# A change to a kernel

A Trainium2 kernel in raw Bass. Each change is traced through the code before it is run; then its result is given, and at the end why.

## The inputs

From the reference program:

~~~python
kernel_name = 'mk_flamingo_gated_d4_seqx_r8_16d327'
~~~

The reference program's inputs, by name, type and shape:

~~~text
x: float32 [4, 512, 128]
ctx_1024: float32 [4, 77, 128]
mask_SxS2_bk0: bool [512, 77]
mask_BxS2_ik0: int32 [4, 77]
mask_BxS2_if1: int32 [4, 77]
g_xattn: float32 [4]
g_ffn: float32 [4]
L0_xattn_Wq: float32 [128, 128]
L0_xattn_bq: float32 [128]
L0_xattn_Wk: float32 [128, 128]
L0_xattn_bk: float32 [128]
L0_xattn_Wv: float32 [128, 128]
L0_xattn_bv: float32 [128]
L0_xattn_Wo: float32 [128, 128]
L0_xattn_bo: float32 [128]
L0_ffn_Win: float32 [128, 64]
L0_ffn_bin_: float32 [64]
L0_ffn_W1: float32 [64, 16]
L0_ffn_b1: float32 [64, 16]
L0_ffn_W2: float32 [64, 16]
L0_ffn_b2: float32 [64]
L0_ffn_Wout: float32 [64, 128]
L0_ffn_bout: float32 [128]
L1_xattn_Wq: float32 [128, 128]
L1_xattn_bq: float32 [128]
L1_xattn_Wk: float32 [128, 128]
L1_xattn_bk: float32 [128]
L1_xattn_Wv: float32 [128, 128]
L1_xattn_bv: float32 [128]
L1_xattn_Wo: float32 [128, 128]
L1_xattn_bo: float32 [128]
L1_xattn_w1: float32 [64, 3]
L1_xattn_b1: float32 [64]
L1_xattn_w2: float32 [64, 64]
L1_xattn_b2: float32 [64]
L1_xattn_w3: float32 [1, 64]
L1_xattn_b3: float32 [1]
L1_ffn_router_w: float32 [128, 4]
L1_ffn_router_b: float32 [4]
L1_ffn_w1: float32 [4, 128, 512]
L1_ffn_w3: float32 [4, 128, 512]
L1_ffn_w2: float32 [4, 512, 128]
L2_xattn_Wq: float32 [128, 128]
L2_xattn_bq: float32 [128]
L2_xattn_Wk: float32 [128, 128]
L2_xattn_bk: float32 [128]
L2_xattn_Wv: float32 [128, 128]
L2_xattn_bv: float32 [128]
L2_xattn_Wo: float32 [128, 128]
L2_xattn_bo: float32 [128]
L2_ffn_gate_w: float32 [8, 128]
L2_ffn_rms_w: float32 [128]
L2_ffn_W1: float32 [8, 352, 128]
L2_ffn_W2: float32 [8, 352, 128]
L2_ffn_W3: float32 [8, 128, 352]
L3_xattn_W: float32 [128, 128]
L3_xattn_diagonal: float32 [128]
L3_ffn_W_experts: float32 [8, 128, 128]
L3_ffn_b_experts: float32 [8, 128]
L3_ffn_W_router: float32 [8, 128]
L3_ffn_b_router: float32 [8]
~~~

## The kernel

This version passes the check below. Parts that the changes do not touch are left out, as marked.

~~~python
import math
from contextlib import ExitStack
from itertools import chain
import concourse.bass as bass
from concourse import mybir
F32 = mybir.dt.float32
F32R = mybir.dt.float32r
BF16 = mybir.dt.bfloat16
ALU = mybir.AluOpType
ACT = mybir.ActivationFunctionType
AX = mybir.AxisListType
P = 128
T = 4
N = P * T
# ... lines 15 to 22 left out
J = H // G
# ... lines 24 to 29 left out
LAYERS = 4
HALVES = LAYERS * STREAMS
LAG = 2
MOE1 = 4
F1 = 512
MOE2 = 8
F2 = 352
MOE3 = 8
EMAX = 8
QK = 96
LG = 16
M0, I0 = 64, 16
C0 = M0 * I0 // P
def kind(u):
    half, i = u
    return half + str(i // STREAMS)
# ... lines 46 to 64 left out
class Signal:
    def __init__(self, sem, seen, counts, name):
        self.sem, self.counts = sem, counts.setdefault(name, {})
        self.seen, self.total = seen.get(name, {}), 0
    def up(self, *key, by=1):
        self.total += by
        self.counts[key] = self.total
        return (self.sem, by)
    def at(self, *key):
        return (self.sem, self.seen[key] if self.seen else 1)
def build(nc, a, out, seen, counts):
    with ExitStack() as ctx:
        sems = []
        def sb(name, shape, dt=F32):
            return ctx.enter_context(nc.sbuf_tensor(name, shape, dt))
        def sig(name):
            s = ctx.enter_context(nc.semaphore(name))
            sems.append(s)
            return Signal(s, seen, counts, name)
# ... lines 84 to 91 stand in the diff
        ones_r = sb("ones_r", [2, P], F32R)
        onesb = sb("onesb", [1, P], BF16)
        minus_half = sb("minus_half", [P, T])
        gates_col = sb("gates_col", [P, 2, LAYERS])
# ... lines 96 to 113 left out
        f0_bias = sb("f0_bias", [P, 1])
        m1_router = sb("m1_router", [P, MOE1])
        m1_rb = sb("m1_rb", [1, MOE1])
        m1_w1 = [sb(f"m1_w1_{part}", [P, MOE1, F1], F32R) for part in ("hi", "lo")]
        m1_w3 = [sb(f"m1_w3_{part}", [P, MOE1, F1], F32R) for part in ("hi", "lo")]
        m1_w2 = sb("m1_w2", [P, MOE1, F1 // P, P])
        m2_router = sb("m2_router", [P, MOE2])
        m2_rms = sb("m2_rms", [P, 1])
        m2_w1 = [sb(f"m2_w1_{part}", [P, MOE2 * F2], F32R) for part in ("hi", "lo")]
        m2_w2 = [sb(f"m2_w2_{part}", [P, MOE2 * F2], F32R) for part in ("hi", "lo")]
# ... lines 124 to 131 stand in the diff
        VP = sb("VP", [S2, H, 32])
        lg = [sb(f"lg{s}", [P, T, LG]) for s in range(SIDES)]
        x = [sb(f"x{b}", [P, T, P]) for b in range(STREAMS)]
# ... lines 135 to 141 left out
        with ExitStack() as pro:
            def tmp(name, shape, dt=F32):
                return pro.enter_context(nc.sbuf_tensor(name, shape, dt))
# ... lines 145 to 158 left out
            nat3x = tmp("nat3x", [P, P])
            t_w1T = tmp("t_w1T", [3, 64])
            nat_t1 = tmp("nat_t1", [64, 3])
            nat_t2 = tmp("nat_t2", [64, 64])
            NCH = MOE2 * F2 // P
# ... lines 164 to 170 stand in the diff
            nat_r = tmp("nat_r", [MOE2, 2, P])
            nat_f0 = tmp("nat_f0", [C0, 4, P])
            nat_bin = tmp("nat_bin", [C0, M0 // C0])
            f0_wout = tmp("f0_wout", [M0, P])
            f0_b2 = tmp("f0_b2", [M0, 1])
            f0_bout = tmp("f0_bout", [P, 1])
            m8 = tmp("m8", [P, T, S2], mybir.dt.uint8)
            mf = spare[:, 0:T * S2].rearrange("p (t k) -> p t k", t=T)
            quad_b = tmp("quad_b", [P, 4, J])
            landed = {n: sig("landed_" + n) for n in ("small", "gates", "turn", "m2_w1", "m2_w2", "m2_w3", "m3", "m1", "rest", "mask", "f0", "rows")}
            zeroed = sig("zeroed")
            const = sig("const")
# ... lines 183 to 188 stand in the diff
                for src, dst in items:
                    k = src.shape[0]
                    if row and (width + k > 512):
                        groups.append((load, row))
                        row, width = [], 0
# ... lines 194 to 205 stand in the diff
                             (natwo[:], Wo[1][:])])
            grouped("turn", [(nat_t1[:], t_w1T[:]), (nat_t2[:], t_w2T[:]), (nat_r[:, 0, :], m2_router[:]),
                             (nat_r[:, 1, :], m3_router[:]), (nat_f0[:, 0, :], f0_cols[:, 0, :]),
                             (nat_f0[:, 3, :], f0_cols[:, 1, :]), (nat_f0[:, 2, :], f0_cols[:, 2, :])])
            last_turn = len(groups) - 1
            grouped("mask", [(mf[:, t, :], mask_k[:, t * P:(t + 1) * P]) for t in range(T)])
# ... lines 212 to 218 left out
            def _(sp):
                for i, n in enumerate(("Wq", "Wk", "Wv")):
                    sp.dma_start(nat1[i][:], a[f"L1_xattn_{n}"]).then_inc(*landed["turn"].up(by=16))
                sp.dma_start(nat3x[:], a["L3_xattn_W"]).then_inc(*landed["turn"].up(by=16))
                sp.dma_start(natwo[:], a["L1_xattn_Wo"]).then_inc(*landed["turn"].up(by=16))
                sp.dma_start(nat_t1[:], a["L1_xattn_w1"]).then_inc(*landed["turn"].up(by=16))
                sp.dma_start(nat_t2[:], a["L1_xattn_w2"]).then_inc(*landed["turn"].up(by=16))
                sp.dma_start(nat_r[:, 0, :], a["L2_ffn_gate_w"]).then_inc(*landed["turn"].up(by=16))
                sp.dma_start(nat_r[:, 1, :], a["L3_ffn_W_router"]).then_inc(*landed["turn"].up(by=16))
# ... lines 228 to 234 left out
                sp.dma_start(nat_bin[:], a["L0_ffn_bin_"].rearrange("(c m) -> c m", c=C0)) \
                    .then_inc(*landed["turn"].up("all", by=16))
                for l in (0, 2):
                    for n, w in (("Wq", Wq), ("Wk", Wk), ("Wv", Wv), ("Wo", Wo)):
                        sp.dma_start(w[l][:], a[f"L{l}_xattn_{n}"]).then_inc(*landed["small"].up(by=16))
                for l in range(3):
                    for row in (bo_f[0:1, l, :], bo_f[1:2, l, :]):
                        sp.dma_start(row, a[f"L{l}_xattn_bo"].rearrange("(o n) -> o n", o=1)) \
                            .then_inc(*landed["small"].up(by=16))
                    sp.dma_start(bv[:, l:l + 1], a[f"L{l}_xattn_bv"].rearrange("(n o) -> n o", o=1)) \
                        .then_inc(*landed["small"].up(by=16))
                for src, dst in ((a["L3_xattn_diagonal"], diag), (a["L1_xattn_b1"], t_b1), (a["L1_xattn_b2"], t_b2),
                                 (a["L0_ffn_b2"], f0_b2), (a["L0_ffn_bout"], f0_bout), (a["L2_ffn_rms_w"], m2_rms)):
                    sp.dma_start(dst[:], src.rearrange("(n o) -> n o", o=1)).then_inc(*landed["small"].up(by=16))
                sp.dma_start(t_w3[:], a["L1_xattn_w3"].rearrange("o n -> n o")).then_inc(*landed["small"].up(by=16))
                sp.dma_start(t_b3[:], a["L1_xattn_b3"].partition_broadcast(S2)).then_inc(*landed["small"].up(by=16))
                sp.dma_start(nat_in[:], a["L0_ffn_Win"]).then_inc(*landed["small"].up(by=16))
                sp.dma_start(f0_wout[:], a["L0_ffn_Wout"]).then_inc(*landed["small"].up(by=16))
# ... lines 253 to 260 stand in the diff
                    sp.dma_start(ctxn[b][:, 0:P], a["ctx_1024"][b]).then_inc(*in_ctx[b].up("all", by=16))
                    for i, n in enumerate(("mask_BxS2_ik0", "mask_BxS2_if1")):
                        sp.dma_start(mk_i[b][:, i:i + 1], a[n][b].rearrange("(k o) -> k o", o=1)).then_inc(*landed["rows"].up(by=16))
                        sp.dma_start(mr_i[b][:, i, :], a[n][b].rearrange("(o k) -> o k", o=1)).then_inc(*landed["rows"].up("all", by=16))
                for name in ("small", "rest", "gates"):
                    sp.wait_ge(*landed[name].at("all"))
            @block.scalar
            def _(act):
                act.dma_start(m8[:], a["mask_SxS2_bk0"].rearrange("(p t) k -> p t k", t=T)) \
                    .then_inc(*landed["mask"].up("all", by=16))
                act.dma_start(nat_m1[:], a["L2_ffn_W1"].rearrange("e n d -> (e n) d").rearrange("(c p) d -> p c d", p=P)) \
                    .then_inc(*landed["m2_w1"].up("all", by=16))
                act.dma_start(nat_m2[:], a["L2_ffn_W2"].rearrange("e n d -> (e n) d").rearrange("(c p) d -> p c d", p=P)) \
                    .then_inc(*landed["m2_w2"].up("all", by=16))
                act.dma_start(nat_e, a["L3_ffn_W_experts"].rearrange("e o i -> o e i")).then_inc(*landed["m3"].up("all", by=16))
# ... lines 276 to 283 stand in the diff
                    if i == first_turn:
                        act.wait_ge(*landed["m1"].at("all"))
# ... lines 286 to 291 stand in the diff
                    if i in split:
                        act.wait_ge(*turned.at(i))
                        for src, dst, at in row:
                            op = act.activation(dst[0], bank[i % 8][:, at:at + P], ACT.Copy)
                        op.then_inc(*keptA.up(i))
                    elif i % 2:
# ... lines 298 to 303 left out
            def _(pool):
# ... lines 305 to 308 left out
                pool.memset(onesb[:], 1.0).then_inc(*zeroed.up("all"))
                pool.wait_ge(*zeroed.at("all"))
                pool.affine_select(out=ident[:], in_=ident[:], compare_op=ALU.not_equal, fill=1.0, base=0,
                                   pattern=[[-1, P]], channel_multiplier=1).then_inc(*const.up("ident"))
                for c in range(C0):
                    pool.dma_start(f0_out[:, c, :],
                                 a["L0_ffn_Wout"][c * 8:c * 8 + 8, :].unsqueeze(1).to_broadcast([8, I0, P])) \
                        .then_inc(*landed["f0"].up("all", by=16))
# ... lines 317 to 326 left out
                pool.memset(pk[:], 0.0).then_inc(*zeroed.up("last"))
                pool.wait_ge(*zeroed.at("last"))
                pool.tensor_copy(KT[QK:QK + H, :, :], ident[QK:QK + H, QK:QK + H].unsqueeze(2).to_broadcast([H, H, S2])) \
# ... lines 330 to 336 stand in the diff
                dve.wait_ge(*landed["mask"].at("all"))
                dve.tensor_copy(mf[:], m8[:]).then_inc(*folded.up("mask8"))
                dve.wait_ge(*folded.at("mask8"))
                dve.tensor_scalar(mf[:], mf[:], -1.0, OFF, ALU.add, ALU.mult).then_inc(*folded.up("mask"))
                dve.wait_ge(*folded.at("mask"))
                dve.tensor_copy(mask_q[:], mf[:])
# ... lines 343 to 350 stand in the diff
                    if i == first_turn:
                        dve.wait_ge(*keptA.at("m1", m1_w1[0].name))
                        dve.tensor_tensor(m1_w1[1][:], raw_w1, m1_w1[0][:].bitcast(F32), ALU.subtract) \
                            .then_inc(*folded.up("m1"))
                        dve.wait_ge(*folded.at("m1"))
                    if i == first_turn:
                        dve.wait_ge(*landed["turn"].at("all"))
                        dve.tensor_copy(nat_b3[:], nat_b[:].unsqueeze(1).to_broadcast([3 * 2 * G, 3, 32])).then_inc(*folded.up("b3"))
# ... lines 359 to 363 left out
                        dve.tensor_tensor(nat_f0[:, 3, :], nat_f0[:, 3, :], nat_f0[:, 1, :], ALU.add).then_inc(*folded.up("b1"))
                    if i == m2_last:
# ... lines 366 to 368 left out
                        dve.wait_ge(*landed["small"].at("all"))
# ... lines 370 to 374 left out
                        dve.wait_ge(*landed["f0"].at("all"))
# ... lines 376 to 422 left out
            def _(pe):
                pe.wait_ge(*const.at("ident"))
                for i, (load, row) in enumerate(groups):
                    pe.wait_ge(*landed[load].at("all"))
# ... lines 427 to 440 left out
                pe.wait_ge(*landed["small"].at("all"))
# ... lines 442 to 448 left out
def main(nc, a, out, v):
    ctx, sb, sig, bank = v["ctx"], v["sb"], v["sig"], v["bank"]
    ident, identb = v["ident"], v["identb"]
    quad, hmask, ones, onesb, minus_half, gates_col = (v[n] for n in (
        "quad", "hmask", "ones", "onesb", "minus_half", "gates_col"))
    WqR, WkR, Wv, Wo, bo, ones_r, bcol, W3x, diag = (v[n] for n in (
        "WqR", "WkR", "Wv", "Wo", "bo", "ones_r", "bcol", "W3x", "diag"))
    t_w1b, t_b1, t_b2, t_w2T, t_w3, t_b3 = (v[n] for n in ("t_w1b", "t_b1", "t_b2", "t_w2T", "t_w3", "t_b3"))
    f0_in, f0_out, f0_cols, f0_bias = (v[n] for n in ("f0_in", "f0_out", "f0_cols", "f0_bias"))
    mask_q, mask_k = v["mask_q"], v["mask_k"]
# ... lines 459 to 465 stand in the diff
        return [sb(f"{name}{s}", shape, dt) for s in range(SIDES)]
    def each(name, shape, dt=F32):
        return [sb(f"{name}{b}", shape, dt) for b in range(STREAMS)]
# ... lines 469 to 471 left out
    xfa, xff = sb("xfa", [P, N]), two("xff", [P, N])
    xna, xnf = sb("xna", [P, T, P]), sb("xnf", [P, T, P])
    stats = {"A": [sb("stats_a", [P, T, 6])] * SIDES, "F": two("stats_f", [P, T, 6])}
    mv = {"A": [sb("mv_a", [P, T, 2])] * SIDES, "F": two("mv_f", [P, T, 2])}
    rstd = {"A": [sb("rstd_a", [P, 4, T])] * SIDES, "F": two("rstd_f", [P, 4, T])}
# ... lines 477 to 492 stand in the diff
    nm3 = sb("nm3", [P, T])
    Ksp = sb("Ksp", [QK, G, S2])
    qsum = sb("qsum", [P, G])
    NPT = 5
    PTs = sb("PTs", [P, NPT, N])
    PT = [PTs[:, i, :] for i in range(NPT)]
    Os = sb("Os", [P, 2, N])
    rden = sb("rden", [P, G, T, J])
    att = sb("att", [P, T, P])
# ... lines 502 to 508 stand in the diff
    Eq = room[:, 2 * N:2 * N + 3 * J * S2].rearrange("p (i w) -> p i w", i=3)
    Z = sb("Z", [P, 2, T, H])
# ... lines 511 to 516 left out
     x_turned, xf_ready, xf_high, xf_low, x_done) = (sig(n) for n in (
        "ctx_turned ctx_ready row_stats mean_var rstd_ready x_normal "
        "x_turned xf_ready xf_high xf_low x_done").split())
# ... lines 520 to 523 left out
    (block_psum, maxima, maxima_turned, maxima_ready, block_less_max,
     block_exp, block_squared, temp_vector, temp_psum, temp_scalar) = (sig(n) for n in (
        "block_psum maxima maxima_turned maxima_ready block_less_max "
        "block_exp block_squared temp_vector temp_psum temp_scalar").split())
    (scores_psum, probs_ready, out_psum, out_kept, out_turned, out_divided,
     att_turned, attT_ready, x1_parts, x2_relu, x3_inverse) = (sig(n) for n in (
# ... lines 530 to 538 stand in the diff
        "oT_ready result_psum stored").split())
    ov = out.rearrange("s (p t) d -> s p t d", t=T)
    MHA = ("A0", "A1", "A2")
    NS = T * G
    chunks = {"F1": [(e, i, o, m) for e in range(MOE1) for i, (o, m) in enumerate(pieces(F1))],
              "F2": [(e, i, o, m) for e in range(MOE2) for i, (o, m) in enumerate(pieces(F2))]}
    Q0 = 5
    S0 = Q0 + G
    S1 = S0 + NS
    RING = (1, 0, 2)
    TURN = (4, 5)
# ... lines 550 to 557 stand in the diff
        if k in MHA:
            return S1 + (13 if k == "A1" else 3)
        return {"F0": 5, "A3": 12}.get(k, 11)
# ... lines 561 to 569 stand in the diff
            block, after = (1.8, 0.8) if k == "A1" else (0.5, 0.6)
            return [1.0] * S0 + [block] * NS + [after] * (steps_pre(k) - S1) + [0.75] * steps_body(k) + [0.6] * steps_tail(k)
        return [1.0] * (steps_pre(k) + steps_body(k))
    def steps_f(u):
        return steps_body(kind(u)) + steps_tail(kind(u))
# ... lines 575 to 604 left out
        assert all(next(t, None) is None for t in tracks.values())
    with nc.Block() as block:
        @block.sync
        def _(sp):
# ... lines 609 to 613 left out
        def _(pool):
# ... lines 615 to 645 left out
        def _(act):
# ... lines 647 to 653 left out
            def pre(u):
# ... lines 655 to 660 left out
                for i in range(steps_pre(k)):
                    if k in MHA:
# ... lines 663 to 665 left out
                        if i == 3:
# ... lines 667 to 669 left out
                            for g in range(G):
                                act.activation(Ksp[:, g, :].bitcast(F32R), bank[0][0:QK, g * S2:(g + 1) * S2], ACT.Identity,
                                               bias=bcol[0:QK, l, 1, g:g + 1],
# ... lines 673 to 684 left out
                        if l == 1 and S0 + 2 <= i < S1 + 2:
# ... lines 686 to 692 left out
                            for j in range(0 if by_dve(n) else J):
                                op = act.activation(Eb[:, n % 3, j * S2:(j + 1) * S2],
                                                    bank[RING[(G + n) % 3]][:, j * S2:(j + 1) * S2], ACT.Exp, scale=ROOT,
                                                    bias=nms[:, t, g * J + j:g * J + j + 1],
                                                    accum_out=Z[:, 0, t, g * J + j:g * J + j + 1])
                            op.then_inc(*block_exp.up(u, n))
                        if i == S1 + 2:
                            act.wait_ge(*maxima_turned.at(u))
                            for g in range(G):
                                act.activation(Qs[QK:QK + H, g, :], bank[3][QK:QK + H, :], ACT.Copy).then_inc(*maxima_ready.up(u, g))
                        if i == S1 + 6:
                            act.wait_ge(*temp_psum.at(u, 0))
                            act.activation(hid[:, 0, :], bank[0][0:64, 0:H], ACT.Gelu, bias=t_b1[:, 0:1]).then_inc(*temp_scalar.up(u, 0))
                        if i == S1 + 8:
                            act.wait_ge(*temp_psum.at(u, 1))
                            act.activation(hid[:, 1, :], bank[1][0:64, 0:H], ACT.Gelu, bias=t_b2[:, 0:1]).then_inc(*temp_scalar.up(u, 1))
# ... lines 709 to 716 left out
                    elif k == "A3":
                        if i == 6:
                            act.wait_ge(*q_psum.at(u, 0))
                            act.activation(x1r[0], bank[0][:], ACT.Relu).then_inc(*q_high.up(u, 0))
                        if i == 11:
                            act.wait_ge(*maxima_turned.at(u))
# ... lines 723 to 737 stand in the diff
                l = int(k[1])
                if k in MHA:
                    for h in range(H):
# ... lines 741 to 745 left out
                        act.activation(PT[h % NPT][0:S2, :], bank[h % 2][0:S2, :], ACT.Exp,
                                       scale=invt[:, 2, h:h + 1] if l == 1 else ROOT,
                                       bias=mk[b][:, 2:3] if l == 2 else 0.0).then_inc(*probs_ready.up(u, h))
# ... lines 749 to 753 left out
                if k == "A3":
                    act.wait_ge(*scores_psum.at(u, 0))
                    act.activation(PT[0][0:S2, :], bank[0][0:S2, :], ACT.Exp, bias=mk[b][:, 3:4]).then_inc(*probs_ready.up(u, 0))
# ... lines 757 to 760 left out
                def room_in(n):
                    if n >= 3:
                        act.wait_ge(*ffn_psum.at(u, n - 3))
                    elif n == 0 and u[1]:
                        act.wait_ge(*last_use(("F", u[1] - 1)))
                if k == "F0":
                    for c in range(C0):
                        act.wait_ge(*chunk_psum.at(u, c))
                        room_in(c)
                        act.activation(hb[c % 3], bank[TURN[c % 2]][:], ACT.Relu, scale=f0_cols[:, 0, c:c + 1],
                                       bias=f0_cols[:, 1, c:c + 1]).then_inc(*chunk_act.up(u, c))
                        yield
                    yield
                if k in chunks:
                    for n, (e, i, o, m) in enumerate(chunks[k]):
                        act.wait_ge(*chunk_psum.at(u, n, "up"))
                        room_in(n)
                        act.activation(hb[n % 3][0:m, :], bank[TURN[0]][0:m, :], ACT.Tanh, scale=0.5).then_inc(*chunk_act.up(u, n))
                        yield
# ... lines 780 to 786 stand in the diff
                for i in range(steps_tail(k)):
                    if k in MHA and i == 0:
                        copy_out(u, G - 1)
# ... lines 790 to 798 stand in the diff
        @block.vector
        def _(dve):
            def divide(u, g):
# ... lines 802 to 807 left out
                dve.tensor_tensor(att[:, :, 32 * g:32 * g + 32].rearrange("p t (j d) -> p t j d", d=HD),
                                  turned[:, :, :, 0:HD], rden[:, g].unsqueeze(3).to_broadcast([P, T, J, HD]),
                                  ALU.mult).then_inc(*out_divided.up(u, g))
            def pre(u):
                half, s, k, b = u[0], side(u), kind(u), stream(u)
                l = int(k[1])
                def statistics():
                    if source(u) is None:
                        dve.wait_ge(*in_x[b].at("all"))
                    else:
                        dve.wait_ge(*x_done.at(source(u)))
# ... lines 819 to 824 left out
                def normalize():
# ... lines 826 to 829 left out
                    for t in range(T):
                        dve.tensor_scalar(xn[:, t, :], x[b][:, t, :], mv[half][s][:, t, 0:1], rstd[half][s][:, 1, t:t + 1],
                                          ALU.subtract, ALU.mult).then_inc(*x_normal.up(u, t))
                    if k == "F2":
                        for t in range(T):
                            dve.wait_ge(*x_normal.at(u, t))
                            dve.scalar_tensor_tensor(out=x[b][:, t, :], in0=xn[:, t, :], scalar=gates_col[:, 1, 2:3],
                                                     in1=x[b][:, t, :], op0=ALU.mult, op1=ALU.add).then_inc(*x_normal.up(u, t, "x"))
# ... lines 838 to 842 left out
                def two_largest(E):
# ... lines 844 to 846 left out
                    dve.tensor_copy(lg[s][:, :, 0:E], bank[6][:, 0:T * E].rearrange("p (t e) -> p t e", e=E)) \
                        .then_inc(*logits_vector.up(u, "logits"))
                    dve.wait_ge(*logits_vector.at(u, "logits"))
                    for t in range(T):
                        dve.max(top[:, t, :], lg[s][:, t, :]).then_inc(*logits_vector.up(u, "top", t))
                    dve.wait_ge(*logits_vector.at(u, "top", T - 1))
                    dve.tensor_tensor(gw[s][:, :, 0:E], lg[s][:, :, 0:E], top[:, :, 0:1].to_broadcast([P, T, E]),
                                      ALU.subtract).then_inc(*logits_less_max.up(u))
                    dve.memset(top[:, :, 2:8], PAD).then_inc(*logits_vector.up(u, "two"))
                    dve.wait_ge(*logits_vector.at(u, "two"))
                    for t in range(T):
                        dve.match_replace(chosen[:, t, :], in_to_replace=top[:, t, :], in_values=lg[s][:, t, :],
                                          imm_value=-PAD).then_inc(*logits_vector.up(u, "rep", t))
                    dve.wait_ge(*logits_vector.at(u, "rep", T - 1))
                    dve.tensor_tensor(chosen[:, :, 0:E], chosen[:, :, 0:E], lg[s][:, :, 0:E], ALU.not_equal) \
                        .then_inc(*logits_vector.up(u, "sel"))
                def weigh_experts(E):
                    dve.wait_ge(*gates_exp.at(u))
                    dve.wait_ge(*logits_vector.at(u, "sel"))
                    if k == "F3":
                        dve.tensor_reduce(gs[s][:, 0, :], gw[s][:, :, 0:E], AX.X, ALU.add).then_inc(*logits_vector.up(u, "sum"))
                        dve.wait_ge(*logits_vector.at(u, "sum"))
                    dve.tensor_tensor(gw[s][:, :, 0:E], gw[s][:, :, 0:E], chosen[:, :, 0:E], ALU.mult) \
                        .then_inc(*logits_vector.up(u, "kept"))
                    dve.wait_ge(*logits_vector.at(u, "kept"))
                    if k != "F3":
                        dve.tensor_reduce(gs[s][:, 0, :], gw[s][:, :, 0:E], AX.X, ALU.add).then_inc(*logits_vector.up(u, "sum"))
# ... lines 874 to 893 stand in the diff
                    if i == 2:
                        normalize()
                    if k in MHA:
                        if i == 4:
                            dve.wait_ge(*k_high.at(u, G - 1))
                            for g in range(G):
                                dve.scalar_tensor_tensor(out=Ksp[32:64, g, :], in0=bank[0][32:64, g * S2:(g + 1) * S2],
                                                         scalar=bcol[32:64, l, 1, g:g + 1], in1=Ksp[32:64, g, :],
                                                         op0=ALU.add, op1=ALU.subtract).then_inc(*k_low.up(u, g))
                        if i == 5:
                            dve.wait_ge(*v_psum.at(u))
                            dve.wait_ge(*masks_ready.at("all", b))
# ... lines 906 to 913 left out
                        if Q0 + 2 <= i < Q0 + 2 + G:
                            g = i - Q0 - 2
                            dve.wait_ge(*q_high.at(u, g))
                            dve.scalar_tensor_tensor(out=Qs[64:QK, g, :], in0=bank[RING[g % 3]][64:QK, :],
                                                     scalar=bcol[64:QK, l, 0, g:g + 1], in1=Qs[64:QK, g, :].bitcast(F32),
                                                     op0=ALU.add, op1=ALU.subtract).then_inc(*q_low.up(u, g))
# ... lines 920 to 950 left out
                        if i == S1 + 4:
# ... lines 952 to 960 left out
                            dve.tensor_scalar(zt[:], zt[:], 1.0 / S2, None, ALU.subtract).then_inc(*temp_vector.up(u, "z3"))
# ... lines 962 to 973 left out
                        if i == S1 + 12:
# ... lines 975 to 977 left out
                            dve.tensor_scalar(invt[:, 2, :], invt[:, 1, :], 0.5, None, ALU.mult).then_inc(*temp_vector.up(u, "invt"))
                    elif k == "A3":
                        if i == 5:
                            dve.wait_ge(*x2_relu.at(u))
                            dve.tensor_scalar(x2r[:], x2r[:], diag[:, 0:1], None, ALU.mult).then_inc(*x1_parts.up(u, "raw"))
                            dve.wait_ge(*x1_parts.at(u, "raw"))
                            dve.tensor_copy(x2p[:, 0, 0:S2], x2r[:]).then_inc(*x1_parts.up(u, "high"))
                            dve.wait_ge(*x1_parts.at(u, "high"))
                            dve.tensor_tensor(x2p[:, 1, 0:S2], x2r[:], x2p[:, 0, 0:S2].bitcast(F32), ALU.subtract) \
                                .then_inc(*q_low.up(u, 1))
                        if i == 7:
                            dve.wait_ge(*q_high.at(u, 0))
                            dve.scalar_tensor_tensor(out=x1r[1], in0=bank[0][:], scalar=0.0, in1=x1r[0].bitcast(F32),
                                                     op0=ALU.max, op1=ALU.subtract).then_inc(*x1_parts.up(u, "low"))
                        if i == 9:
                            dve.wait_ge(*block_psum.at(u, 0))
                            dve.tensor_reduce(nm3[:], bank[1][:, 0:T * S2E].rearrange("p (t k) -> p t k", k=S2E)[:, :, 0:S2], AX.X, ALU.max,
                                              negate=True).then_inc(*maxima.up(u, 0))
                    elif k in router:
# ... lines 997 to 1003 stand in the diff
                            weigh_experts(E)
                    yield
            def body(u):
                half, s, k, b = u[0], side(u), kind(u), stream(u)
                l = int(k[1])
                gate = gates_col[:, 0 if k[0] == "A" else 1, l:l + 1]
# ... lines 1010 to 1016 left out
                if k == "A3":
# ... lines 1018 to 1024 left out
                    dve.tensor_scalar(gs3[:, 1, :], gs3[:, 0, :], gate, None, ALU.mult).then_inc(*x3_inverse.up(u, "gate"))
# ... lines 1026 to 1031 left out
                    op.then_inc(*x_done.up(u))
# ... lines 1033 to 1037 left out
                def gated(e):
                    dve.wait_ge(*ffn_psum.at(u, "expert", e))
# ... lines 1040 to 1042 left out
                    op.then_inc(*x_done.up(*((u,) if e + 1 == router[k][2] else (u, e))))
                if k in chunks:
                    todo = chunks[k]
                    for n in range(len(todo) + LATE):
                        if n < len(todo):
# ... lines 1048 to 1050 left out
                            dve.scalar_tensor_tensor(out=h, in0=h, scalar=1.0, in1=bank[TURN[0]][0:m, :], op0=ALU.add, op1=ALU.mult) \
                                .then_inc(*chunk_silu.up(u, n))
                            dve.wait_ge(*chunk_silu.at(u, n))
                            dve.wait_ge(*chunk_psum.at(u, n))
                            dve.tensor_tensor(h, h, bank[TURN[1]][0:m, :], ALU.mult).then_inc(*chunk_ready.up(u, n))
                        if n >= LATE and ends_expert(k, n - LATE):
# ... lines 1057 to 1071 stand in the diff
                    if k in MHA and i == 2:
                        divide(u, G - 1)
                    if i == steps_tail(k) - 1:
                        l = int(k[1])
                        dve.wait_ge(*result_psum.at(u))
                        dve.scalar_tensor_tensor(out=x[b][:].rearrange("p t d -> p (t d)"), in0=bank[3 if half == "A" else 4][:],
                                                 scalar=gates_col[:, 0 if k[0] == "A" else 1, l:l + 1],
                                                 in1=x[b][:].rearrange("p t d -> p (t d)"), op0=ALU.mult, op1=ALU.add) \
                            .then_inc(*x_done.up(u))
# ... lines 1081 to 1083 left out
        def _(pe):
            reader = {}
# ... lines 1086 to 1096 left out
            def pre(u):
# ... lines 1098 to 1100 left out
                def transpose_x():
                    free(c)
                    for t in range(T):
                        pe.wait_ge(*(x_normal.at(u, t, "y") if k == "F2" else x_normal.at(u, t)))
                        pe.transpose(bank[c][:, t * P:(t + 1) * P], xn[:, t, :], ident[:]).then_inc(*x_turned.up(u, t))
                    reader[c] = (xf_ready, u)
                for i in range(steps_pre(k)):
# ... lines 1108 to 1209 left out
                    elif k in router:
                        w, b, E = router[k]
                        if i == 5:
                            free(c)
                            pe.wait_ge(*xf_ready.at(u))
                            if b is not None:
                                pe.matmul(bank[c][:, 0:T * E], ones[0:1, 0:P], b[0:1, None, :].to_broadcast([1, T, E]),
                                          start=True, stop=False)
                            for t in range(T):
                                op = pe.matmul(bank[c][:, t * E:(t + 1) * E], xf[:, t * P:(t + 1) * P], w[:],
                                               start=b is None, stop=b is None or t == T - 1)
                            op.then_inc(*logits_psum.up(u))
# ... lines 1222 to 1230 stand in the diff
            def body(u):
                half, s, k, y = u[0], side(u), kind(u), stream(u)
                l = int(k[1])
                if k in MHA:
# ... lines 1235 to 1305 left out
                if k in chunks:
# ... lines 1307 to 1311 left out
                    def down(n):
# ... lines 1313 to 1320 left out
                        op.then_inc(*ffn_psum.up(u, n))
# ... lines 1322 to 1324 left out
                    for n, (e, i, o, m) in enumerate(todo):
# ... lines 1326 to 1331 left out
                        if n == 0:
                            pe.wait_ge(*xf_low.at(u))
                        exact(bank[bu][0:m, :], wu, wul, xf_hi[s], xf_lo[s]).then_inc(*chunk_psum.up(u, n, "up"))
                        reader[bu] = (chunk_silu, u, n)
                        free(bg)
                        exact(bank[bg][0:m, :], wg, wgl, xf_hi[s], xf_lo[s]).then_inc(*chunk_psum.up(u, n))
# ... lines 1338 to 1341 left out
                    for n in range(len(todo) - LATE, len(todo)):
                        down(n)
                        if n + 1 == len(todo):
                            ffn_psum.counts[(u, "end")] = ffn_psum.counts[(u, n)]
                        yield
# ... lines 1347 to 1375 stand in the diff
                            op = pe.transpose(bank[4][:, t * P:(t + 1) * P], oT[:, t * P:(t + 1) * P], ident[:])
                        op.then_inc(*result_psum.up(u))
                        reader[4] = (x_done, u)
                    if k in MHA and i == 1:
# ... lines 1380 to 1387 left out
                    if k in MHA and i == 5:
# ... lines 1389 to 1394 left out
                        op.then_inc(*result_psum.up(u))
# ... lines 1396 to 1407 left out
def kernel(**inputs):
# ... lines 1409 to 1412 left out
    def program(seen, counts):
        nc = _bacc.Bacc("TRN2", target_bir_lowering=False, num_devices=1)
        arrays, args = {}, {}
        for name in _INS:
            arr = _np.ascontiguousarray(inputs[name])
            arrays[f"in_{name}_dram"] = arr
            args[name] = nc.dram_tensor(f"in_{name}_dram", arr.shape, _mybir.dt.from_np(arr.dtype),
                                        kind="ExternalInput").ap()
# ... lines 1421 to 1423 left out
    counts = {}
# ... lines 1425 to 1428 left out
~~~

## The check

Each version is built for the chip and then run in the instruction-level simulator with its race detector on. The run must end, and the outputs must be finite and agree with the reference within bounds. A version can fail by a data race, a semaphore race, a deadlock, NaN or inf, wrong values, a read of memory that it has not written, or a refusal by the build. The simulator fills memory that was never written with NaN and refuses most reads of bytes that still belong to an earlier tile.

## Change 1, to the kernel above

~~~diff
--- before.py
+++ after.py
@@ -84,8 +84,6 @@
         bank = [ctx.enter_context(nc.psum_tensor(f"bank{i}", [P, 512], F32)) for i in range(8)]
         ident = sb("ident", [P, P])
         identb = sb("identb", [P, P], BF16)
-        pick1 = sb("pick1", [2 * MOE1, MOE1], F32R)
-        pick2 = sb("pick2", [2 * MOE2, MOE2], F32R)
         quad = sb("quad", [P, 4, J])
         hmask = sb("hmask", [P, J])
         ones = sb("ones", [P, P])
@@ -124,8 +122,8 @@
         m2_w3 = sb("m2_w3", [P, MOE2, 3, P])
         m3_router = sb("m3_router", [P, MOE3])
         m3_rb = sb("m3_rb", [1, MOE3])
-        m3_w = sb("m3_w", [P, MOE3, P])
-        m3_b = sb("m3_b", [2 * MOE3, P])
+        m3_w = [sb(f"m3_w_{part}", [P, MOE3 * P], F32R) for part in ("hi", "lo")]
+        m3_b = sb("m3_b", [MOE3, P])
         mask_q = sb("mask_q", [P, T, S2], BF16)
         mask_k = sb("mask_k", [S2, N], BF16)
         KT = sb("KT", [QK + H, H, S2], F32R)
@@ -164,7 +162,7 @@
             early = m2_w3[:].rearrange("p e c d -> p (e c d)")
             raw_w1 = early[:, 0:MOE1 * F1].rearrange("p (e f) -> p e f", e=MOE1)
             nat_e = early[:, MOE1 * F1:MOE1 * F1 + MOE3 * P].rearrange("p (e f) -> p e f", e=MOE3)
-            raw_w3 = tmp("raw_w3", [P, MOE1, F1])[:]
+            raw_w3 = m1_w2[:].rearrange("p e c d -> p e (c d)")
             nat_m1 = tmp("nat_m1", [P, NCH, P])
             nat_m2 = tmp("nat_m2", [P, NCH, P])
             nat_m3 = tmp("nat_m3", [P, MOE2, F2])
@@ -183,6 +181,7 @@
             turned = sig("turned")
             keptA, keptD = sig("kept_act"), sig("kept_dve")
             folded = sig("folded")
+            m1_low = sig("m1_low")
             groups = []
             def grouped(load, items):
                 row, width = [], 0
@@ -194,12 +193,12 @@
                     row.append((src, dst, width))
                     width += k
                 groups.append((load, row))
-            def split_parts(load, nat, w):
-                grouped(load, [(nat[:, c, :], [part[:, c * P:(c + 1) * P] for part in w]) for c in range(NCH)])
-                return list(range(len(groups) - -(-NCH // 4), len(groups)))
+            def split_parts(load, nat, w, count=NCH):
+                grouped(load, [(nat[:, c, :], [part[:, c * P:(c + 1) * P] for part in w]) for c in range(count)])
+                return list(range(len(groups) - -(-count // 4), len(groups)))
             split = split_parts("m2_w1", nat_m1, m2_w1)
             split += split_parts("m2_w2", nat_m2, m2_w2)
-            grouped("m3", [(nat_e[:, e, :], m3_w[:, e, :]) for e in range(MOE3)])
+            split += split_parts("m3", nat_e, m3_w, MOE3)
             first_turn = len(groups)
             grouped("turn", [(nat1[0][:], Wq[1][:]), (nat1[1][:], Wk[1][:]), (nat1[2][:], Wv[1][:]), (nat3x[:], W3x[:])])
             grouped("turn", [(nat_b3[:].rearrange("r q c -> r (q c)"), bcol[0:QK].rearrange("p l i g -> p (l i g)")),
@@ -253,8 +252,7 @@
                 sp.dma_start(m1_router[:], a["L1_ffn_router_w"]).then_inc(*landed["small"].up(by=16))
                 sp.dma_start(m1_rb[:], a["L1_ffn_router_b"].rearrange("(o n) -> o n", o=1)).then_inc(*landed["small"].up(by=16))
                 sp.dma_start(m3_rb[:], a["L3_ffn_b_router"].rearrange("(o n) -> o n", o=1)).then_inc(*landed["small"].up(by=16))
-                sp.dma_start(m3_b[0:MOE3, :], a["L3_ffn_b_experts"]).then_inc(*landed["small"].up(by=16))
-                sp.dma_start(m3_b[MOE3:2 * MOE3, :], a["L3_ffn_b_experts"]).then_inc(*landed["small"].up("all", by=16))
+                sp.dma_start(m3_b[:], a["L3_ffn_b_experts"]).then_inc(*landed["small"].up("all", by=16))
                 xv = a["x"].rearrange("s (p t) d -> s p t d", t=T)
                 for b in range(STREAMS):
                     sp.dma_start(x[b][:], xv[b]).then_inc(*in_x[b].up("all", by=16))
@@ -276,8 +274,6 @@
                 act.dma_start(raw_w1, a["L1_ffn_w1"].rearrange("e d f -> d e f")).then_inc(*landed["m1"].up(by=16))
                 act.dma_start(raw_w3, a["L1_ffn_w3"].rearrange("e d f -> d e f")).then_inc(*landed["m1"].up("all", by=16))
                 act.dma_start(nat_m3[:], a["L2_ffn_W3"].rearrange("e m n -> m e n")).then_inc(*landed["m2_w3"].up("all", by=16))
-                act.dma_start(m1_w2[:], a["L1_ffn_w2"].rearrange("e (c p) d -> p e c d", p=P)) \
-                    .then_inc(*landed["rest"].up("all", by=16))
                 act.dma_start(graw[:, 0, :], a["g_xattn"].partition_broadcast(P)).then_inc(*landed["gates"].up(by=16))
                 act.dma_start(graw[:, 1, :], a["g_ffn"].partition_broadcast(P)).then_inc(*landed["gates"].up("all", by=16))
                 for i, (_, row) in enumerate(groups):
@@ -286,6 +282,9 @@
                         for raw, w in ((raw_w1, m1_w1), (raw_w3, m1_w3)):
                             act.activation(w[0][:], raw, ACT.Copy).then_inc(*keptA.up("m1", w[0].name))
                     if i == m2_last:
+                        act.wait_ge(*m1_low.at("m1_w3"))
+                        act.dma_start(m1_w2[:], a["L1_ffn_w2"].rearrange("e (c p) d -> p e c d", p=P)) \
+                            .then_inc(*landed["rest"].up("all", by=16))
                         act.wait_ge(*landed["gates"].at("all"))
                         act.activation(gates_col[:], graw[:], ACT.Tanh)
                         act.wait_ge(*folded.at("m1"))
@@ -330,7 +329,8 @@
                     .then_inc(*zeroed.up("heads"))
                 pool.wait_ge(*zeroed.at("heads"))
                 pool.wait_ge(*keptA.at("m1", m1_w3[0].name))
-                pool.tensor_tensor(m1_w3[1][:], raw_w3, m1_w3[0][:].bitcast(F32), ALU.subtract)
+                pool.tensor_tensor(m1_w3[1][:], raw_w3, m1_w3[0][:].bitcast(F32), ALU.subtract) \
+                    .then_inc(*m1_low.up("m1_w3"))
             @block.vector
             def _(dve):
                 dve.wait_ge(*zeroed.at("all"))
@@ -343,8 +343,6 @@
                 dve.wait_ge(*const.at("ident"))
                 dve.tensor_copy(identb[:], ident[:])
                 dve.tensor_copy(ones_r[:], ones[0:2, :])
-                for pick, e in ((pick1, MOE1), (pick2, MOE2)):
-                    dve.tensor_tensor(pick[:], ident[0:2 * e, 0:e], ident[0:2 * e, e:2 * e], ALU.add)
                 dve.wait_ge(*const.at("quad"))
                 dve.tensor_reduce(hmask[:], quad[:].rearrange("p q j -> p j q"), AX.X, ALU.add)
                 for i, (_, row) in enumerate(groups):
@@ -459,7 +457,6 @@
     router = {"F1": (v["m1_router"], v["m1_rb"], MOE1), "F2": (v["m2_router"], None, MOE2),
               "F3": (v["m3_router"], v["m3_rb"], MOE3)}
     KT, VP, lg, pk = (v[n] for n in ("KT", "VP", "lg", "pk"))
-    pick = {"F1": v["pick1"], "F2": v["pick2"], "F3": v["pick2"]}
     m1_w1, m1_w3, m1_w2, m2_w1, m2_w2, m2_w3, m2_rms, m3_w, m3_b = (v[n] for n in (
         "m1_w1", "m1_w3", "m1_w2", "m2_w1", "m2_w2", "m2_w3", "m2_rms", "m3_w", "m3_b"))
     def two(name, shape, dt=F32):
@@ -477,16 +474,15 @@
     Qs = sb("Qs", [P, G, N], F32R)
     x1r = (Qs[:, 0, :], Qs[:, 3, :])
     nmT3 = Qs[0:1, 1, :]
-    parts = two("parts", [P, 3, N], F32R)
+    parts = two("parts", [P, 2, N], F32R)
     xf_hi = [q[:, 0, :] for q in parts]
     xf_lo = [q[:, 1, :] for q in parts]
-    gT = [q[0:2 * EMAX, 2, :] for q in parts]
+    gT = [q[0:MOE3, :] for q in xff]
     nm = sb("nm", [P, T, H])
     ksum = sb("ksum", [P, G])
     top = sb("top", [P, T, 8])
     chosen = sb("chosen", [P, T, LG])
     gw = two("gw", [P, T, EMAX])
-    gp = two("gp", [P, T, 2 * EMAX])
     gs = two("gs", [P, 2, T])
     gs3 = sb("gs3", [P, 2, T])
     x2r = sb("x2r", [P, S2])
@@ -502,7 +498,6 @@
     attT = Os[:, 0, :]
     hb3 = sb("hb", [P, 3, N])
     hb = [hb3[:, i, :] for i in range(3)]
-    xw = hb[0:2]
     oT = hb[2]
     room = PTs[:].rearrange("p i n -> p (i n)")
     Eb = room[:, 0:3 * J * S2].rearrange("p (i w) -> p i w", i=3)
@@ -530,9 +525,9 @@
         "scores_psum probs_ready out_psum out_kept out_turned out_divided "
         "att_turned attT_ready x1_parts x2_relu x3_inverse").split())
     (logits_psum, logits_vector, logits_less_max, gates_exp, gates_turned,
-     gates_ready, share_psum, share_ready, share_used) = (sig(n) for n in (
+     gates_ready) = (sig(n) for n in (
         "logits_psum logits_vector logits_less_max gates_exp gates_turned "
-        "gates_ready share_psum share_ready share_used").split())
+        "gates_ready").split())
     (chunk_psum, chunk_act, chunk_silu, chunk_ready, ffn_psum,
      oT_ready, result_psum, stored) = (sig(n) for n in (
         "chunk_psum chunk_act chunk_silu chunk_ready ffn_psum "
@@ -550,8 +545,10 @@
     LATE = 2
     def ends_expert(k, n):
         return n + 1 == len(chunks[k]) or chunks[k][n + 1][0] > chunks[k][n][0]
+    E3 = 4
+    tiles = [(t, e) for t in range(T) for e in range(0, MOE3, E3)]
     def last_use(w):
-        return result_psum.at(w) if kind(w) in ("F0", "F3") else ffn_psum.at(w, "end")
+        return result_psum.at(w) if kind(w) == "F0" else ffn_psum.at(w, "end")
     def by_dve(n):
         return n % 2 == 1
     def steps_pre(k):
@@ -561,9 +558,9 @@
     def steps_body(k):
         if k in MHA:
             return H + 1
-        return {"A3": 3, "F0": C0 + 1, "F3": MOE3 + 1}.get(k) or len(chunks[k]) + LATE
+        return {"A3": 3, "F0": C0 + 1, "F3": len(tiles)}.get(k) or len(chunks[k]) + LATE
     def steps_tail(k):
-        return 7 if k in MHA else 2 if k in ("F0", "F3") else 0
+        return 7 if k in MHA else 2 if k == "F0" else 0
     def weights_a(u):
         k = kind(u)
         if k in MHA:
@@ -723,15 +720,16 @@
                             act.activation(nmT3, bank[2][0:1, :], ACT.Copy).then_inc(*maxima_ready.up(u))
                     elif k in router:
                         E = router[k][2]
-                        if i == 5 and k in chunks:
+                        if i == 5:
                             act.wait_ge(*xf_ready.at(u))
                             act.activation(xf_hi[s], xff[s][:], ACT.Copy).then_inc(*xf_high.up(u))
                         if i == 7:
                             act.wait_ge(*logits_less_max.at(u))
                             act.activation(gw[s][:, :, 0:E], gw[s][:, :, 0:E], ACT.Exp).then_inc(*gates_exp.up(u))
                         if i == 10 and k == "F3":
+                            act.wait_ge(*xf_low.at(u))
                             act.wait_ge(*gates_turned.at(u))
-                            act.activation(gT[s][0:2 * E, :], bank[6][0:2 * E, :], ACT.Copy).then_inc(*gates_ready.up(u))
+                            act.activation(gT[s], bank[6][0:E, :], ACT.Copy).then_inc(*gates_ready.up(u))
                     yield
             def body(u):
                 half, s, k, b = u[0], side(u), kind(u), stream(u)
@@ -780,7 +778,7 @@
                     for _ in range(LATE):
                         yield
                 if k == "F3":
-                    for _ in range(MOE3 + 1):
+                    for _ in tiles:
                         yield
             def tail(u):
                 k = kind(u)
@@ -790,9 +788,9 @@
                     if k in MHA and i == 4:
                         act.wait_ge(*att_turned.at(u))
                         act.activation(attT, bank[2][:], ACT.Copy).then_inc(*attT_ready.up(u))
-                    if k[0] == "F" and i == 0:
+                    if k == "F0" and i == 0:
                         act.wait_ge(*ffn_psum.at(u, "end"))
-                        act.activation(oT, bank[7][:], ACT.Identity, bias=f0_bias[:, 0:1] if k == "F0" else 0.0) \
+                        act.activation(oT, bank[7][:], ACT.Identity, bias=f0_bias[:, 0:1]) \
                             .then_inc(*oT_ready.up(u))
                     yield
             run(pre, body, tail)
@@ -874,20 +872,12 @@
                         dve.wait_ge(*logits_vector.at(u, "sum"))
                     dve.reciprocal(gs[s][:, 1, :], gs[s][:, 0, :]).then_inc(*logits_vector.up(u, "inv"))
                     dve.wait_ge(*logits_vector.at(u, "inv"))
-                    if k in chunks:
-                        dve.tensor_scalar(gs[s][:, 1, :], gs[s][:, 1, :], gates_col[:, 1, int(k[1]):int(k[1]) + 1], 0.5, ALU.mult, ALU.mult) \
-                            .then_inc(*logits_vector.up(u, "gated"))
-                        dve.wait_ge(*logits_vector.at(u, "gated"))
+                    dve.tensor_scalar(gs[s][:, 1, :], gs[s][:, 1, :], gates_col[:, 1, int(k[1]):int(k[1]) + 1],
+                                      0.5 if k in chunks else 1.0, ALU.mult, ALU.mult).then_inc(*logits_vector.up(u, "gated"))
+                    dve.wait_ge(*logits_vector.at(u, "gated"))
                     dve.tensor_tensor(gw[s][:, :, 0:E], gw[s][:, :, 0:E],
                                       gs[s][:, 1, :].unsqueeze(2).to_broadcast([P, T, E]), ALU.mult) \
                         .then_inc(*logits_vector.up(u, "whole"))
-                    if k in chunks:
-                        return
-                    dve.wait_ge(*logits_vector.at(u, "whole"))
-                    dve.tensor_copy(gp[s][:, :, 0:E].bitcast(F32R), gw[s][:, :, 0:E]).then_inc(*logits_vector.up(u, "high"))
-                    dve.wait_ge(*logits_vector.at(u, "high"))
-                    dve.tensor_tensor(gp[s][:, :, E:2 * E], gw[s][:, :, 0:E], gp[s][:, :, 0:E], ALU.subtract) \
-                        .then_inc(*logits_vector.up(u, "gates"))
                 for i in range(steps_pre(k)):
                     if i == 0:
                         statistics()
@@ -997,7 +987,7 @@
                         E = router[k][2]
                         if i == 6:
                             two_largest(E)
-                            if k in chunks:
+                            if True:
                                 dve.wait_ge(*xf_high.at(u))
                                 dve.tensor_tensor(xf_lo[s], xff[s][:], xf_hi[s].bitcast(F32), ALU.subtract).then_inc(*xf_low.up(u))
                         if i == 8:
@@ -1057,15 +1047,20 @@
                             gated(todo[n - LATE][0])
                         yield
                 if k == "F3":
-                    for e in range(MOE3):
-                        dve.wait_ge(*share_psum.at(u, e))
-                        if e >= 2:
-                            dve.wait_ge(*ffn_psum.at(u, e - 2))
-                        elif e == 0:
-                            dve.wait_ge(*last_use(("F", u[1] - 1)))
-                        dve.tensor_tensor(xw[e % 2], xff[s][:], bank[TURN[e % 2]][:], ALU.mult).then_inc(*share_used.up(u, e))
+                    dve.wait_ge(*ffn_psum.at(u, "bias"))
+                    dve.tensor_tensor(x[b][:].rearrange("p t d -> p (t d)"), bank[7][:],
+                                      x[b][:].rearrange("p t d -> p (t d)"), ALU.add).then_inc(*x_done.up(u, "bias"))
+                    dve.wait_ge(*x_done.at(u, "bias"))
+                    for n, (t, e) in enumerate(tiles):
+                        dve.wait_ge(*chunk_psum.at(u, n))
+                        for j in range(E3):
+                            if e + j:
+                                dve.wait_ge(*x_done.at(u, t, e + j - 1))
+                            dve.scalar_tensor_tensor(out=x[b][:, t, :], in0=bank[TURN[n % 2]][:, j * P:(j + 1) * P],
+                                                     scalar=gw[s][:, t, e + j:e + j + 1], in1=x[b][:, t, :],
+                                                     op0=ALU.mult, op1=ALU.add).then_inc(*x_done.up(u, t, e + j))
                         yield
-                    yield
+                    x_done.counts[(u,)] = x_done.counts[(u, T - 1, MOE3 - 1)]
             def tail(u):
                 half, s, k, b = u[0], side(u), kind(u), stream(u)
                 for i in range(steps_tail(k)):
@@ -1222,9 +1217,9 @@
                             reader[c] = (logits_vector, u, "logits")
                         if i == 9 and k == "F3":
                             free(c)
-                            pe.wait_ge(*logits_vector.at(u, "gates"))
+                            pe.wait_ge(*logits_vector.at(u, "whole"))
                             for t in range(T):
-                                op = pe.transpose(bank[c][0:2 * E, t * P:(t + 1) * P], gp[s][:, t, 0:2 * E], ident[:])
+                                op = pe.transpose(bank[c][0:E, t * P:(t + 1) * P], gw[s][:, t, 0:E], ident[:])
                             op.then_inc(*gates_turned.up(u))
                             reader[c] = (gates_ready, u)
                     yield
@@ -1347,29 +1342,26 @@
                 if k == "F3":
                     pe.wait_ge(*gates_ready.at(u))
                     free(7)
-                    pe.matmul(bank[7][:], m3_b[:], gT[s].bitcast(F32), start=True, stop=False)
-                    for e in range(MOE3):
-                        d = TURN[e % 2]
+                    for t in range(T):
+                        op = pe.matmul(bank[7][:, t * P:(t + 1) * P], gT[s][:, t * P:(t + 1) * P], m3_b[:], start=t == 0, stop=t == T - 1)
+                    op.then_inc(*ffn_psum.up(u, "bias"))
+                    reader[7] = (x_done, u, "bias")
+                    pe.wait_ge(*xf_low.at(u))
+                    for n, (t, e) in enumerate(tiles):
+                        d = TURN[n % 2]
                         free(d)
-                        pe.matmul(bank[d][:], pick[k][:, e:e + 1].to_broadcast([2 * MOE3, P]), gT[s], start=True, stop=True) \
-                            .then_inc(*share_psum.up(u, e))
-                        reader[d] = (share_used, u, e)
-                        if e:
-                            pe.wait_ge(*share_used.at(u, e - 1))
-                            pe.matmul(bank[7][:], m3_w[:, e - 1, :], xw[(e - 1) % 2], start=False, stop=False) \
-                                .then_inc(*ffn_psum.up(u, e - 1))
+                        for xp, wp in ((xf_lo, 0), (xf_hi, 1), (xf_hi, 0)):
+                            op = pe.matmul(bank[d][:], xp[s][:, t * P:(t + 1) * P], m3_w[wp][:, e * P:(e + E3) * P],
+                                           start=xp is xf_lo, stop=xp is xf_hi and wp == 0)
+                        op.then_inc(*chunk_psum.up(u, n))
+                        reader[d] = (x_done, u, t, e + E3 - 1)
                         yield
-                    pe.wait_ge(*share_used.at(u, MOE3 - 1))
-                    pe.matmul(bank[7][:], m3_w[:, MOE3 - 1, :], xw[(MOE3 - 1) % 2], start=False, stop=True) \
-                        .then_inc(*ffn_psum.up(u, MOE3 - 1))
-                    ffn_psum.counts[(u, "end")] = ffn_psum.counts[(u, MOE3 - 1)]
-                    reader[7] = (oT_ready, u)
-                    yield
+                    ffn_psum.counts[(u, "end")] = ffn_psum.counts[(u, "bias")]
             def tail(u):
                 k = kind(u)
                 l = int(k[1])
                 for i in range(steps_tail(k)):
-                    if k[0] == "F" and i == 1:
+                    if k == "F0" and i == 1:
                         free(4)
                         pe.wait_ge(*oT_ready.at(u))
                         for t in range(T):
~~~

### Trace

1. The hunks in order.
 - `pick1` and `pick2` go.
 - `m3_w` becomes two F32R tensors [128, 1024]; `m3_b` shrinks to 8 rows.
 - `raw_w3` becomes a view of `m1_w2`.
 - A signal `m1_low` is added.
 - `split_parts` takes a count, and the m3 groups join `split`.
 - One `m3_b` DMA goes, and the "all" key moves to the other.
 - The `m1_w2` DMA moves to `m2_last` behind `m1_low`; the pool subtraction increments it.
 - `parts` shrinks to 2 planes, and `gT` becomes rows 0:8 of `xff`.
 - `gp`, `xw` and three share signals go.
 - `tiles`, `last_use`, and step counts change.
 - ACT makes `xf_hi` for F3 too, and writes `gT` after `xf_low`.
 - The F0 tail alone stays.
 - DVE folds the gate into `gw`, adds a bias from bank 7, then accumulates 32 products from banks 4 and 5.
 - PE transposes `gw`, does four bias matmuls, then three matmuls per tile.

2. Does the alias of `raw_w3` lose bytes? The view of [128,4,4,128] as [128,4,512] matches. The first DMA into it is covered by `act.wait_ge(*landed["m1"].at("all"))`. Readers are ACT's copy into `m1_w3[0]` and the pool's subtraction. The pool waits for `keptA.at("m1", m1_w3[0].name)`, which ACT raises on its read's completion, and raises `m1_low` on its own completion. ACT waits for that before the new DMA. Both reads therefore precede the overwrite, and `sp` still waits for `landed["rest"]`.

3. Can that new wait form a cycle? ACT raises "m1" at `first_turn`, and the new wait is at `m2_last`, whose definition is left out. The passing code has `act.wait_ge(*folded.at("m1"))` in that same `m2_last` block, and DVE raises `folded` "m1" only after ACT's `first_turn` copy. An `m2_last` before `first_turn` would have hung already, so ACT has issued both copies by then. The printed pool waits before the subtraction are on `zeroed` and `keptA`. Lines 317 to 326 of the pool are not visible.

4. Group arithmetic: NCH = 8*352/128 = 22, so six groups each for m2_w1 and m2_w2, indices 0-5 and 6-11. For m3, count 8 gives two groups, 12 and 13, so `first_turn` is 14 as before. Group 12 holds e 0..3 at offsets 0,128,256,384; group 13 holds e 4..7. ACT writes `dst[0]`, and the low half is made on the existing DVE split path, whose lines are not printed. `nat_e[:, e, :]` is [o, i], transposed to [i, o] in columns e*128+o.

5. Space: `m3_w` grows by 4096 bytes per partition, `parts` falls by 2*2048, `gp` by 512, the picks by 48. In the prologue the 8192-byte `raw_w3` goes. Neither peak grows.

6. Does `gT` overwrite rows 0:8 of `xff` while someone still reads them? Readers in F3 are the router matmuls on PE, ACT's `xf_hi` copy and DVE's `xf_lo` subtraction. The ACT write waits for `xf_low`, whose producer waited for `xf_high`. It also waits for `gates_turned`, on transposes PE issued after the router matmuls; the Trainium skill's TensorE page says matmuls start and complete in program order. All three readers are done. The old DVE `xw` products that read `xff` in the body are gone.

7. Does the next user of that side overwrite `gT` before the bias matmuls read it? The new `xff` contents come from PE's `transpose_x`, announced by `x_turned`. Those are issued after the body of the earlier same-side unit in the two-sided scheme, so PE order puts the bias reads first. The schedule lines are left out, but `xf_hi` in F1 and F2 leans on the same spacing; for F3 the tile matmuls on `parts` are covered by the same order.

8. The gate transposes: `gw[s][:, t, 0:8]` is [128,8] into `bank[c][0:8, ...]`, with `free(c)` waiting for DVE's copy of the logits. PE now waits for "whole", which `weigh_experts` still raises. Key "gates" has no other printed waiter. `gs` is multiplied by a [P,1] pointer and the immediate 1.0 for F3, both legal, followed by a wait for "gated".

9. Bias: lhsT is `gT[:, t*128:...]` [8,128] F32, rhs `m3_b` [8,128] F32, both starting at partition 0, output [tokens, d]. Only t = 0 has start. The PSUM page of the Trainium skill says `first_mm` clears the whole bank's bits, and a later matmul onto clear bits overwrites; the four column ranges are disjoint, so each holds its own product. DVE waits for `ffn_psum` "bias", which is on t = 3, after the other three.

10. Tiles: 4 t times e in (0, 4) gives 8. First n=0: t=0, e=0, bank 4; PE has waited for `xf_low`. Flags: `xp is xf_lo` is true only for the first matmul, and stop only for the third. The products lo*hi, hi*lo, hi*hi are all F32R with 512 columns, one bank. n=2 (t=1, e=0) takes bank 4 again: `free` waits for reader (x_done, u, 0, 3), the last of tile 0's four DVE reads. n=7: t=3, e=4, bank 5, reader key (u,3,7).

11. DVE: tile 0, j=0 has e+j = 0 and relies on the preceding "bias" wait. j=1 waits for (u,0,0). Tile 1, e=4, j=0 waits for (u,0,3). Tile 7 ends with (u,3,7). Every update of `x[b][:, t, :]` waits for the one before, as the VectorE page's warning on same-engine reads requires. `gw` as scalar is ordered through "whole", the PE transpose, `gates_ready` and "bias". One PSUM input per instruction, all starting at partition 0.

12. Are the trailing count assignments run? `x_done.counts[(u,)]` follows the last yield; the final `assert all(next(t, None) is None ...)` drains generators, and an exhausted body runs its last line. The value equals the last of the in-order DVE increments. `x_done.at(u)` for the store hence covers all 33 updates. `ffn_psum` "end" is set likewise.

13. Do step counts agree? `steps_body` F3 is 8; ACT yields over `tiles`, DVE and PE yield once per tile: 8 each. The tail is 0. `steps_pre` is 11, so i == 10 is reached. PE step n needs DVE step n-2, DVE step n needs PE step n: no loop.

14. `hb` is no longer used by F3, and F3 units come last, so dropping the DVE wait on `last_use` leaves no unprotected buffer. F0's tail keeps `oT_ready`.

15. Values: x gains gate*w_e*(W_e x + b_e) summed over experts, with the gate folded into `gw` for both terms, matching the former tail's scaled addition. No fault was found. The riskiest access is `gT` laid over `xff`, closed by `act.wait_ge(*xf_low.at(u))` and the `gates_turned` wait. The forecast is a pass, with remaining doubt in the unprinted schedule and pool lines.

Verdict before the run: it passes the check (chance of passing: 86 in 100).

### Result

The version passed the check. It also gave the right result on a Trainium2 chip.

## Why change 1 passed

A near version failed with a data race:

~~~text
RaceCondition: Single-core race (core 0)
READ(x0) without proper synchronization with prior op WRITE(x0) which is DVE instruction #1882, but this READ is only synchronized with DVE instructions through #1881.
Prior Instruction I-6261 : DVE TensorScalarPtr wait:S[chunk_psum]>=353 out=[dt.float32@x0_set:[[512, 128], [1, 128]]] in=[dt.float32@bank4_set:[[512, 128], [1, 128]], dt.float32@gw0_set:[[32, 128], [1, 1]], dt.float32@x0_set:[[512, 128], [1, 128]]] op0=AluOpType.mult reverse0=False op1=AluOpType.add reverse1=False apply_transpose=False is_tensor_scalar_addr=False is_scalar_tensor_tensor=True is_tensor_tensor_scan=False negate_second_output=False 
[cut]
~~~

From that version to this one:

~~~diff
--- before.py
+++ after.py
@@ -1055,9 +1055,11 @@
                         dve.wait_ge(*chunk_psum.at(u, n))
                         for j in range(E3):
-                            op = dve.scalar_tensor_tensor(out=x[b][:, t, :], in0=bank[TURN[n % 2]][:, j * P:(j + 1) * P],
-                                                          scalar=gw[s][:, t, e + j:e + j + 1], in1=x[b][:, t, :],
-                                                          op0=ALU.mult, op1=ALU.add)
-                        op.then_inc(*x_done.up(*((u,) if n + 1 == len(tiles) else (u, n))))
+                            if e + j:
+                                dve.wait_ge(*x_done.at(u, t, e + j - 1))
+                            dve.scalar_tensor_tensor(out=x[b][:, t, :], in0=bank[TURN[n % 2]][:, j * P:(j + 1) * P],
+                                                     scalar=gw[s][:, t, e + j:e + j + 1], in1=x[b][:, t, :],
+                                                     op0=ALU.mult, op1=ALU.add).then_inc(*x_done.up(u, t, e + j))
                         yield
+                    x_done.counts[(u,)] = x_done.counts[(u, T - 1, MOE3 - 1)]
             def tail(u):
                 half, s, k, b = u[0], side(u), kind(u), stream(u)
@@ -1353,5 +1355,5 @@
                                            start=xp is xf_lo, stop=xp is xf_hi and wp == 0)
                         op.then_inc(*chunk_psum.up(u, n))
-                        reader[d] = (x_done, u) if n + 1 == len(tiles) else (x_done, u, n)
+                        reader[d] = (x_done, u, t, e + E3 - 1)
                         yield
                     ffn_psum.counts[(u, "end")] = ffn_psum.counts[(u, "bias")]
~~~

The place most easily broken is the DVE accumulation into `x[b][:, t, :]`. For each token tile t, eight expert products follow the bias add, and each reads and rewrites the same 128 columns. Two consecutive DVE instructions then form a read-after-write in SBUF. The VectorE page warns that the pipeline drain does not make this safe.

The line that holds it is `dve.wait_ge(*x_done.at(u, t, e + j - 1))`, paired with `.then_inc(*x_done.up(u, t, e + j))` on every product. The first product of a slice, where `e + j` is 0, is covered by `dve.wait_ge(*x_done.at(u, "bias"))`.

The near version incremented only the last `op` of a tile, so its four products had no wait between them. Its message names a write of `x0` by DVE instruction #1882, with the read synchronized only through #1881. The prior instruction, I-6261, waits on `chunk_psum` and reads `bank4`, which fits the j = 0 product. The reader is cut off; it is likely the j = 1 product.

The other new overlay, `gT` on `xff`, is guarded by `act.wait_ge(*xf_low.at(u))` and `act.wait_ge(*gates_turned.at(u))`. No version without those waits is shown.

The trace in hindsight. Step 11 decided it: it follows the waits from "bias" through (u,0,0), (u,0,3) and (u,3,7), and cites the VectorE warning. That is the hazard the near version met. Step 15 ranked `gT` as riskiest, while the shown failure lay in the accumulation.

The recounts agree: 22 chunks give six groups each, `first_turn` is 14, there are 8 tiles, and 1 + 32 = 33 updates.

Steps 3, 4, 7 and 12 lean on left-out lines: `m2_last` and part of the pool, the DVE split path, the schedule, and the store. The pass removes the doubt about a build refusal, a hang or a reported race there in the simulator; the separate chip result shows right values there.

To carry over. When a change accumulates several products into one SBUF slice on DVE, check that between one product and the next on that slice DVE has a wait that covers the first, or an explicit drain; one increment on the last product of a tile, with no wait between its products, leaves the earlier ones unordered.
